# A change to a kernel

A Trainium2 kernel in Tile for eight cores. Each change is traced through the code before it is run; then its result is given, and at the end why.

## The inputs

From the reference program:

~~~python
kernel_name = 'mk_adj_preln_d4_adj_256_7b1ac9'
~~~

The reference program's inputs, by name, type and shape, before any split over the cores:

~~~text
x: bfloat16 [128, 128, 256]
adj: bfloat16 [128, 128]
L0_gnn_edge_bias: bfloat16 [128, 256]
L0_gnn_gate_weight: bfloat16 [256, 1]
L0_gnn_bias_gate: bfloat16 [128, 1]
L0_gnn_out_edge_bias: bfloat16 [128, 256]
L0_gnn_out_gate_weight: bfloat16 [256, 1]
L0_gnn_out_bias_gate: bfloat16 [128, 1]
L0_gnn_loop_gate: bfloat16 [256, 1]
L1_gnn_Wqkv: bfloat16 [256, 768]
L1_gnn_Wo: bfloat16 [256, 256]
L2_gnn_W1: bfloat16 [256, 512]
L2_gnn_W2: bfloat16 [512, 1024]
L2_gnn_W3: bfloat16 [1024, 256]
L3_gnn_W1: bfloat16 [512, 256]
L3_gnn_b1: bfloat16 [512]
L3_gnn_g1: bfloat16 [512]
L3_gnn_be1: bfloat16 [512]
L3_gnn_W2: bfloat16 [256, 512]
L3_gnn_b2: bfloat16 [256]
L3_gnn_g2: bfloat16 [256]
L3_gnn_be2: bfloat16 [256]
~~~

## The kernel

This version passes the check below.

~~~python
import concourse.bass as bass
import concourse.tile as tile
from concourse import mybir
from concourse.libnrt import PhysicalAddress, logical_to_physical_core_id
from concourse.replica_groups import get_dma_mask_from_physical
BF = mybir.dt.bfloat16
F32 = mybir.dt.float32
ALU = mybir.AluOpType
ACTF = mybir.ActivationFunctionType
AX = mybir.AxisListType
RG = [list(range(8))]
GB = 2
NG = 16 // GB
LA = 2
W = GB * 128
CPB = 512 // W
EPS = 1e-5
def input_shard_spec():
    return {"x": (("core_a", "core_b", "hbm"), None, None)}
def kernel(tc, ins, outs):
    nc = tc.nc
    x_in = ins["x"]
    out = outs[0]
    load = {"act": 0.0, "dve": 22000.0}
    def evict(dst, src, n, relu=False, eng=None, bf_src=False):
        ca = n / 1.2 + 51
        cd = n / 0.96 / (2 if bf_src else 1) + 65
        if eng is None:
            eng = "act" if load["act"] + ca <= load["dve"] + cd else "dve"
        if eng == "act":
            load["act"] += ca
            nc.scalar.activation(dst, src, ACTF.Relu if relu else ACTF.Copy)
        else:
            load["dve"] += cd
            if relu:
                nc.vector.tensor_scalar_max(dst, src, 0.0)
            else:
                nc.vector.tensor_copy(dst, src)
    cst = tc.alloc_tile_pool(name="cst", bufs=1)
    wp = tc.alloc_tile_pool(name="wp", bufs=1)
    xp = tc.alloc_tile_pool(name="xp", bufs=1)
    sm = tc.alloc_tile_pool(name="sm", bufs=4)
    wk = tc.alloc_tile_pool(name="wk", bufs=4)
    ps = tc.alloc_tile_pool(name="ps", bufs=1, space=bass.MemoryType.PSUM)
    banks = {"A": 3, "B": 2, "D": 2, "C": 1}
    def psf(name, tag="B"):
        return ps.tile([128, 512], F32, name=name, tag="ps" + tag, bufs=banks[tag])
    def psb(name, tag="B"):
        return ps.tile([128, 1024], BF, name=name, tag="ps" + tag, bufs=banks[tag])
    adj = cst.tile([128, 128], BF, name="adj")
    nc.sync.dma_start(out=adj[:], in_=ins["adj"][:, :])
    xg = []
    for g in range(NG):
        t = xp.tile([128, GB, 256], BF, name=f"x0_{g}")
        xg.append(t)
        src = x_in[g * GB:(g + 1) * GB, :, :].rearrange("b n d -> n b d")
        nc.sync.dma_start(out=t[:], in_=src)
        if g == 0:
            gw = cst.tile([128, 2, 3], BF, name="gw")
            for i, k in enumerate(["L0_gnn_gate_weight", "L0_gnn_out_gate_weight", "L0_gnn_loop_gate"]):
                nc.scalar.dma_start(out=gw[:, :, i:i + 1], in_=ins[k][:, :].rearrange("(k p) o -> p k o", p=128))
            gb = cst.tile([128, 3], BF, name="gb")
            nc.vector.memset(gb[:, 2:3], 0.0)
            nc.scalar.dma_start(out=gb[:, 0:1], in_=ins["L0_gnn_bias_gate"][:, :])
            nc.scalar.dma_start(out=gb[:, 1:2], in_=ins["L0_gnn_out_bias_gate"][:, :])
            eb = cst.tile([128, 2, 256], BF, name="eb")
            oeb = cst.tile([128, 2, 256], BF, name="oeb")
            for j in range(2):
                nc.scalar.dma_start(out=eb[:, j, :], in_=ins["L0_gnn_edge_bias"][:, :])
                nc.scalar.dma_start(out=oeb[:, j, :], in_=ins["L0_gnn_out_edge_bias"][:, :])
            wqkv = wp.tile([128, 2, 768], BF, name="wqkv")
            nc.sync.dma_start(out=wqkv[:], in_=ins["L1_gnn_Wqkv"][:, :].rearrange("(k p) n -> p k n", p=128))
            wo = wp.tile([128, 2, 256], BF, name="wo")
            nc.sync.dma_start(out=wo[:], in_=ins["L1_gnn_Wo"][:, :].rearrange("(k p) n -> p k n", p=128))
    w1 = wp.tile([128, 2, 512], BF, name="w1")
    nc.sync.dma_start(out=w1[:], in_=ins["L2_gnn_W1"][:, :].rearrange("(k p) n -> p k n", p=128))
    w2 = wp.tile([128, 4, 1024], BF, name="w2")
    nc.sync.dma_start(out=w2[:], in_=ins["L2_gnn_W2"][:, :].rearrange("(k p) n -> p k n", p=128))
    w3 = wp.tile([128, 8, 256], BF, name="w3")
    nc.sync.dma_start(out=w3[:], in_=ins["L2_gnn_W3"][:, :].rearrange("(k p) n -> p k n", p=128))
    f1 = wp.tile([128, 4, 256], BF, name="f1")
    nc.sync.dma_start(out=f1[:], in_=ins["L3_gnn_W1"][:, :].rearrange("(k p) n -> p k n", p=128))
    f2 = wp.tile([128, 2, 512], BF, name="f2")
    nc.sync.dma_start(out=f2[:], in_=ins["L3_gnn_W2"][:, :].rearrange("(k p) n -> p k n", p=128))
    gbe = cst.tile([128, 12], BF, name="gbe")
    for nm, o, w in (("L3_gnn_g1", 0, 4), ("L3_gnn_be1", 4, 4), ("L3_gnn_g2", 8, 2), ("L3_gnn_be2", 10, 2)):
        nc.scalar.dma_start(out=gbe[:, o:o + w], in_=ins[nm].rearrange("(c p) -> p c", p=128))
    identf = cst.tile([128, 128], F32, name="identf")
    nc.gpsimd.memset(identf[:], 0.0)
    nc.gpsimd.affine_select(out=identf[:], in_=identf[:], compare_op=ALU.not_equal, fill=1.0,
                            base=0, pattern=[[-1, 128]], channel_multiplier=1)
    ident = cst.tile([128, 128], BF, name="ident")
    nc.vector.tensor_copy(ident[:], identf[:])
    ones = cst.tile([128, 128], BF, name="ones")
    nc.vector.memset(ones[:], 1.0)
    mhalf = cst.tile([128, 8], F32, name="mhalf")
    nc.gpsimd.memset(mhalf[:], -0.5)
    gbef = cst.tile([128, 12], F32, name="gbef")
    nc.vector.tensor_copy(gbef[:], gbe[:])
    sel = {}
    for nj, w in ((8, 1.0 / 8.0), (4, 1.0 / (8 * 2048.0))):
        s = cst.tile([8 * nj, nj], F32, name=f"sel{nj}")
        nc.vector.tensor_reduce(
            out=s[:], in_=identf[:8 * nj, :8 * nj].rearrange("p (r j) -> p j r", j=nj), axis=AX.X, op=ALU.add)
        nc.vector.tensor_scalar_mul(s[:], s[:], w)
        sel[nj] = s
    def origin_times(a, b, name):
        m = cst.tile([128, 128], BF, name=name + "m")
        nc.vector.tensor_scalar(m[:], a, 0.0, None, op0=ALU.is_le)
        u = cst.tile([128, 128], BF, name=name + "u")
        nc.vector.scalar_tensor_tensor(out=u[:], in0=a, scalar=-1.0, in1=m[:], op0=ALU.add, op1=ALU.mult)
        r = cst.tile([128, 128], BF, name=name)
        nc.vector.scalar_tensor_tensor(out=r[:], in0=u[:], scalar=1.0, in1=b, op0=ALU.add, op1=ALU.mult)
        return r
    pt = psb("adjTp")
    nc.tensor.transpose(pt[:, 0:128], adj[:], ident[:])
    adjT = cst.tile([128, 128], BF, name="adjT")
    nc.vector.tensor_copy(adjT[:], pt[:, 0:128])
    ainT = origin_times(adjT[:], adjT[:], "ainT")
    aoutT = origin_times(adj[:], adjT[:], "aoutT")
    wT = cst.tile([128, 128], BF, name="wT")
    nc.vector.tensor_mul(wT[:], adjT[:], adjT[:])
    mask4 = cst.tile([128, 4, 128], BF, name="mask4")
    adj16 = cst.tile([128, 128], BF, name="adj16")
    nc.vector.tensor_scalar_mul(adj16[:], adj[:], 16.0)
    for j in range(4):
        nc.gpsimd.affine_select(out=mask4[:, j, :], in_=adj16[:], compare_op=ALU.is_ge, fill=-1e30,
                                base=0, pattern=[[-1, 128]], channel_multiplier=1)
    an = cst.tile([128, 128], F32, name="an")
    nc.vector.tensor_add(an[:], adj[:], identf[:])
    anT = cst.tile([128, 128], F32, name="anT")
    nc.vector.tensor_add(anT[:], adjT[:], identf[:])
    dg = cst.tile([128, 4], F32, name="dg")
    nc.vector.reduce_sum(out=dg[:, 0:1], in_=an[:], axis=AX.X)
    nc.vector.reduce_sum(out=dg[:, 1:2], in_=anT[:], axis=AX.X)
    dgs = cst.tile([128, 128], F32, name="dgs")
    nc.vector.tensor_mul(dgs[:], an[:], identf[:])
    nc.vector.reduce_sum(out=dg[:, 2:3], in_=dgs[:], axis=AX.X)
    nc.vector.tensor_add(dg[:, 0:1], dg[:, 0:1], dg[:, 1:2])
    nc.vector.tensor_sub(dg[:, 0:1], dg[:, 0:1], dg[:, 2:3])
    dinv = cst.tile([128, 1], F32, name="dinv")
    nc.gpsimd.tensor_tensor(dinv[:], dg[:, 0:1], mhalf[:, 0:1], ALU.pow)
    anb = cst.tile([128, 128], F32, name="anb")
    nc.vector.tensor_scalar_mul(anb[:], an[:], dinv[:])
    pt2 = psf("ahTp")
    nc.tensor.transpose(pt2[:, 0:128], anb[:], identf[:])
    ahT = cst.tile([128, 128], BF, name="ahT")
    nc.vector.tensor_scalar_mul(ahT[:], pt2[:, 0:128], dinv[:])
    wq3T = wp.tile([128, 2, 3, 256], BF, name="wq3T")
    for s in range(3):
        p = psb(f"wqT{s}")
        for jc in range(2):
            for kc in range(2):
                nc.tensor.transpose(p[:, jc * 256 + kc * 128: jc * 256 + kc * 128 + 128],
                                    wqkv[:, kc, s * 256 + jc * 128: s * 256 + jc * 128 + 128], ident[:])
        evict(wq3T[:, :, s, :], p[:, 0:512].rearrange("p (j c) -> p j c", j=2), 512, bf_src=True)
    amat = wp.tile([128, 2, 256], BF, name="amat")
    wvo = wp.tile([128, 2, 256], BF, name="wvo")
    pa = psf("pa")
    for cc in range(2):
        for jc in range(2):
            nc.tensor.matmul(pa[:, cc * 256:(cc + 1) * 256], lhsT=wq3T[:, jc, 0, cc * 128:(cc + 1) * 128],
                             rhs=wq3T[:, jc, 1, :], start=(jc == 0), stop=(jc == 1))
    evict(amat[:].rearrange("p a b -> p (a b)"), pa[:], 512)
    pv = psf("pv")
    for cc in range(2):
        for jc in range(2):
            nc.tensor.matmul(pv[:, cc * 256:(cc + 1) * 256], lhsT=wq3T[:, jc, 2, cc * 128:(cc + 1) * 128],
                             rhs=wo[:, jc, :], start=(jc == 0), stop=(jc == 1))
    evict(wvo[:].rearrange("p a b -> p (a b)"), pv[:], 512)
    f1T = wp.tile([128, 2, 512], BF, name="f1T")
    f2T = wp.tile([128, 4, 256], BF, name="f2T")
    def prep_l3():
        p = psb("f1Tp", "C")
        for dc in range(2):
            for hc in range(4):
                nc.tensor.transpose(p[:, dc * 512 + hc * 128: dc * 512 + hc * 128 + 128],
                                    f1[:, hc, dc * 128:(dc + 1) * 128], ident[:])
        evict(f1T[:].rearrange("p a b -> p (a b)"), p[:], 1024, bf_src=True)
        p = psb("f2Tp", "C")
        for hc in range(4):
            for oc in range(2):
                nc.tensor.transpose(p[:, hc * 256 + oc * 128: hc * 256 + oc * 128 + 128],
                                    f2[:, oc, hc * 128:(hc + 1) * 128], ident[:])
        evict(f2T[:].rearrange("p a b -> p (a b)"), p[:], 1024, bf_src=True)
    def layernorm_relu(x, nm):
        st = sm.tile([128, GB // 2, 2, 3], F32, name="st_" + nm, tag="st" + nm[0])
        for pr in range(GB // 2):
            nc.vector.bn_stats(out=st[:, pr, :, :].rearrange("p a b -> p (a b)"),
                               in_=x[:, 2 * pr:2 * pr + 2, :].rearrange("p b d -> p d b"))
            load["dve"] += 600
        ve = sm.tile([128, GB], F32, name="ve_" + nm, tag="ve" + nm[0])
        nc.gpsimd.tensor_scalar(ve[:], st[:].rearrange("p a b c -> p (a b) c")[:, :, 2], 1.0 / 256.0, EPS,
                                op0=ALU.mult, op1=ALU.add)
        rs = sm.tile([128, GB], F32, name="rs_" + nm, tag="rs" + nm[0])
        nc.gpsimd.tensor_tensor(rs[:], ve[:], mhalf[:, 0:GB], ALU.pow)
        h = wk.tile([128, GB, 256], BF, name="h_" + nm, tag="h" + nm[0])
        for b in range(GB):
            nc.vector.tensor_scalar(h[:, b, :], x[:, b, :], st[:, b // 2, b % 2, 1:2], rs[:, b:b + 1],
                                    op0=ALU.subtract, op1=ALU.mult)
        nc.vector.tensor_scalar_max(h[:], h[:], 0.0)
        load["dve"] += GB * 252 + GB * 67 + 65
        return h
    def transpose_h(h, nm, pst="B"):
        p = psb("hTp_" + nm, pst)
        pv_ = p[:, 0:2 * W].rearrange("p (c b n) -> p c b n", c=2, b=GB)
        for b in range(GB):
            for c in range(2):
                nc.tensor.transpose(pv_[:, c, b, :], h[:, b, c * 128:(c + 1) * 128], ident[:])
        hT = wk.tile([128, 2, W], BF, name="hT_" + nm, tag="hT" + nm[0])
        evict(hT[:].rearrange("p c n -> p (c n)"), p[:, 0:2 * W], 2 * W, bf_src=True)
        return hT
    def agg_T(h, mT, nch, nm, tag, pst):
        r = wk.tile([128, nch, W], BF, name="ag_" + nm, tag=tag)
        for c0 in range(0, nch, CPB):
            p = psf("agp_" + nm, pst)
            for c in range(c0, c0 + CPB):
                for b in range(GB):
                    o = (c - c0) * W + b * 128
                    nc.tensor.matmul(p[:, o:o + 128], lhsT=h[:, b, c * 128:(c + 1) * 128], rhs=mT[:],
                                     start=True, stop=True)
            evict(r[:, c0:c0 + CPB, :].rearrange("p c n -> p (c n)"), p[:], 512)
        return r
    def linear_T(dst, wgt, src, nk, nm, pst, relu=False, hook=None):
        nm_ = dst.shape[1]
        for m0 in range(0, nm_, CPB):
            p = psf(nm, pst)
            for m in range(m0, m0 + CPB):
                o = (m - m0) * W
                for k in range(nk):
                    nc.tensor.matmul(p[:, o:o + W], lhsT=wgt[:, k, m * 128:(m + 1) * 128], rhs=src[:, k, :],
                                     start=(k == 0), stop=(k == nk - 1))
            if hook:
                hook(m0, p)
            if CPB == 1:
                evict(dst[:, m0, :], p[:], 512, relu=relu)
            else:
                evict(dst[:, m0:m0 + CPB, :], p[:].rearrange("p (c n) -> p c n", c=CPB), 512, relu=relu)
    h3T = xp.tile([128, 4, NG * W], BF, name="h3T")
    bst = cst.tile([128, 2, NG, 2, 3], F32, name="bst")
    def layer0(g, x):
        h = layernorm_relu(x, f"a{g}")
        hT = transpose_h(h, f"a{g}")
        pg = psf(f"pg{g}")
        for b in range(GB):
            o = pg[:, b * 4:b * 4 + 3]
            for k in range(2):
                nc.tensor.matmul(o, lhsT=hT[:, k, b * 128:(b + 1) * 128], rhs=gw[:, k, :], start=(k == 0), stop=False)
            nc.tensor.matmul(o, lhsT=ident[:], rhs=gb[:], start=False, stop=True)
        gt = sm.tile([128, GB, 3], F32, name=f"gt{g}", tag="gt")
        nc.scalar.activation(gt[:], pg[:, 0:4 * GB].rearrange("p (b f) -> p b f", f=4)[:, :, 0:3], ACTF.Tanh, scale=0.5)
        gs = sm.tile([128, GB, 3], F32, name=f"gs{g}", tag="gs")
        nc.gpsimd.tensor_scalar(gs[:], gt[:], 0.5, 0.5, op0=ALU.mult, op1=ALU.add)
        u = wk.tile([128, GB, 256], BF, name=f"u{g}", tag="u")
        for pr in range(GB // 2):
            pin = psf(f"pin{g}")
            nc.tensor.matmul(pin[:], lhsT=ainT[:], rhs=h[:, 2 * pr:2 * pr + 2, :].rearrange("p b d -> p (b d)"),
                             start=True, stop=False)
            nc.tensor.matmul(pin[:], lhsT=ident[:], rhs=eb[:].rearrange("p b d -> p (b d)"), start=False, stop=True)
            pou = psf(f"pou{g}")
            nc.tensor.matmul(pou[:], lhsT=aoutT[:], rhs=h[:, 2 * pr:2 * pr + 2, :].rearrange("p b d -> p (b d)"),
                             start=True, stop=False)
            nc.tensor.matmul(pou[:], lhsT=ident[:], rhs=oeb[:].rearrange("p b d -> p (b d)"), start=False, stop=True)
            for b in (2 * pr, 2 * pr + 1):
                q = (b % 2) * 256
                nc.vector.tensor_scalar_mul(u[:, b, :], h[:, b, :], gs[:, b, 2:3])
                nc.vector.scalar_tensor_tensor(out=u[:, b, :], in0=pin[:, q:q + 256], scalar=gs[:, b, 0:1],
                                               in1=u[:, b, :], op0=ALU.mult, op1=ALU.add)
                nc.vector.scalar_tensor_tensor(out=u[:, b, :], in0=pou[:, q:q + 256], scalar=gs[:, b, 1:2],
                                               in1=u[:, b, :], op0=ALU.mult, op1=ALU.add)
        nc.vector.scalar_tensor_tensor(out=x[:], in0=u[:], scalar=0.0, in1=x[:], op0=ALU.max, op1=ALU.add)
        load["dve"] += GB * (192 + 392 * 2) + GB * 267 + 65
    def layer1(g, x):
        h = layernorm_relu(x, f"b{g}")
        hT = transpose_h(h, f"b{g}", "D")
        tT = wk.tile([128, 2, W], BF, name=f"tT{g}", tag="tT")
        linear_T(tT, amat, hT, 2, f"tTp{g}", "D")
        sc = psf(f"sc{g}", "D")
        nc.tensor.matmul(sc[:, 0:W], lhsT=ident[:], rhs=mask4[:, 0:GB, :].rearrange("p b s -> p (b s)"),
                         start=True, stop=False)
        for b in range(GB):
            for k in range(2):
                nc.tensor.matmul(sc[:, b * 128:(b + 1) * 128], lhsT=tT[:, k, b * 128:(b + 1) * 128],
                                 rhs=hT[:, k, b * 128:(b + 1) * 128], start=False, stop=(b == GB - 1 and k == 1))
        v = wk.tile([128, GB, 256], BF, name=f"v{g}", tag="v")
        for pr in range(GB // 2):
            p = psf(f"vp{g}", "D")
            for j in range(2):
                b = 2 * pr + j
                for k in range(2):
                    nc.tensor.matmul(p[:, j * 256:(j + 1) * 256], lhsT=hT[:, k, b * 128:(b + 1) * 128],
                                     rhs=wvo[:, k, :], start=(k == 0), stop=(k == 1))
            evict(v[:, 2 * pr:2 * pr + 2, :].rearrange("p b d -> p (b d)"), p[:], 512)
        mx = sm.tile([128, GB], F32, name=f"mx{g}", tag="mx")
        nc.vector.tensor_reduce(out=mx[:], in_=sc[:, 0:W].rearrange("p (b s) -> p b s", b=GB), axis=AX.X, op=ALU.max)
        nb = sm.tile([128, GB], F32, name=f"nb{g}", tag="nb")
        nc.vector.tensor_scalar_mul(nb[:], mx[:], -1.0 / 16.0)
        p_ = wk.tile([128, GB, 128], BF, name=f"p{g}", tag="p")
        rsum = sm.tile([128, GB], F32, name=f"rsum{g}", tag="rsum")
        for b in range(GB):
            nc.scalar.activation(p_[:, b, :], sc[:, b * 128:(b + 1) * 128], ACTF.Exp, bias=nb[:, b:b + 1],
                                 scale=1.0 / 16.0, accum_out=rsum[:, b:b + 1])
        load["act"] += GB * 344
        rinv = sm.tile([128, GB], F32, name=f"rinv{g}", tag="rinv")
        nc.vector.reciprocal(rinv[:], rsum[:])
        pp = psb(f"pTp{g}", "D")
        for b in range(GB):
            nc.tensor.transpose(pp[:, b * 128:(b + 1) * 128], p_[:, b, :], ident[:])
        pT = wk.tile([128, W], BF, name=f"pT{g}", tag="pT")
        evict(pT[:], pp[:, 0:W], W, bf_src=True)
        for pr in range(GB // 2):
            py = psf(f"py{g}", "D")
            for j in range(2):
                b = 2 * pr + j
                nc.tensor.matmul(py[:, j * 256:(j + 1) * 256], lhsT=pT[:, b * 128:(b + 1) * 128], rhs=v[:, b, :],
                                 start=True, stop=True)
            for j in range(2):
                b = 2 * pr + j
                nc.vector.scalar_tensor_tensor(out=x[:, b, :], in0=py[:, j * 256:(j + 1) * 256],
                                               scalar=rinv[:, b:b + 1], in1=x[:, b, :], op0=ALU.mult, op1=ALU.add)
        load["dve"] += GB * 133 + 265 + GB * 392
    def layer2(g, x):
        h = layernorm_relu(x, f"c{g}")
        aT = agg_T(h, wT, 2, f"c{g}", "aTc", "A")
        h1 = wk.tile([128, GB, 512], BF, name=f"h1_{g}", tag="h1")
        for b in range(GB):
            p = psf(f"h1p{g}", "A")
            for k in range(2):
                nc.tensor.matmul(p[:], lhsT=aT[:, k, b * 128:(b + 1) * 128], rhs=w1[:, k, :],
                                 start=(k == 0), stop=(k == 1))
            evict(h1[:, b, :], p[:], 512, relu=True)
        a2 = agg_T(h1, wT, 4, f"d{g}", "a2", "A")
        h2T = wk.tile([128, 8, W], BF, name=f"h2T{g}", tag="h2T")
        linear_T(h2T, w2, a2, 4, f"h2p{g}", "A", relu=True)
        su = wk.tile([128, GB, 256], BF, name=f"su{g}", tag="su")
        for pr in range(GB // 2):
            p = psf(f"sup{g}", "A")
            for j in range(2):
                b = 2 * pr + j
                for k in range(8):
                    nc.tensor.matmul(p[:, j * 256:(j + 1) * 256], lhsT=h2T[:, k, b * 128:(b + 1) * 128],
                                     rhs=w3[:, k, :], start=(k == 0), stop=(k == 7))
            evict(su[:, 2 * pr:2 * pr + 2, :].rearrange("p b d -> p (b d)"), p[:], 512)
        for pr in range(GB // 2):
            p = psf(f"x3p{g}", "A")
            sl = slice(2 * pr, 2 * pr + 2)
            nc.tensor.matmul(p[:], lhsT=wT[:], rhs=su[:, sl, :].rearrange("p b d -> p (b d)"), start=True, stop=True)
            nc.vector.tensor_add(x[:, sl, :].rearrange("p b d -> p (b d)"), p[:],
                                 x[:, sl, :].rearrange("p b d -> p (b d)"))
            load["dve"] += 600
    def layer3a(g, x):
        h = layernorm_relu(x, f"d{g}")
        aT = agg_T(h, ahT, 2, f"e{g}", "aTe", "C")
        def stats(m, p):
            nc.vector.bn_stats(out=bst[:, m // 2, g, :, :].rearrange("p c s -> p (c s)"),
                               in_=p[:].rearrange("p (c n) -> p n c", c=2))
            load["dve"] += 600
        linear_T(h3T[:, :, g * W:(g + 1) * W], f1T, aT, 2, f"h3p{g}", "C", hook=stats)
    for g in range(LA):
        layer0(g, xg[g])
        layer1(g, xg[g])
    for g in range(NG + 1):
        if g == 1:
            prep_l3()
        if g >= 1:
            layer3a(g - 1, xg[g - 1])
        if g + LA < NG:
            layer0(g + LA, xg[g + LA])
            layer1(g + LA, xg[g + LA])
        if g < NG:
            layer2(g, xg[g])
    x3s = xg
    def exchange(st, nj, nm):
        p = psf("xp_" + nm)
        nc.tensor.transpose(p[:nj, 0:128], st, identf[:])
        mine = sm.tile([nj, 128], F32, name="mine_" + nm)
        nc.vector.tensor_copy(mine[:], p[:nj, 0:128])
        recv = sm.tile([8 * nj, 128], F32, name="recv_" + nm)
        with tc.collective(replica_groups=RG, shared_outs=[recv[:]], sems=1) as cc:
            inc = cc.remote_dma_broadcast_einops(recv[:], mine[:], remote_sem=cc.sems[0],
                                                 repeat="R j f -> S (R j) f")
            cc.wait_inc(cc.sems[0], inc, acquire=[recv[:]])
        p2 = psf("xq_" + nm)
        nc.tensor.matmul(p2[:, 0:nj], lhsT=recv[:], rhs=sel[nj][:], start=True, stop=True)
        r = sm.tile([128, nj], F32, name="tot_" + nm)
        nc.vector.tensor_copy(r[:], p2[:, 0:nj])
        return r
    def affine(mean, ex2, gam, bet, w, nm):
        v = sm.tile([128, w], F32, name="v_" + nm)
        nc.vector.tensor_mul(v[:], mean, mean)
        nc.vector.tensor_sub(v[:], ex2, v[:])
        nc.vector.tensor_scalar(v[:], v[:], 0.0, EPS, op0=ALU.max, op1=ALU.add)
        r = sm.tile([128, w], F32, name="r_" + nm)
        nc.gpsimd.tensor_tensor(r[:], v[:], mhalf[:, 0:w], ALU.pow)
        s = sm.tile([128, w], F32, name="s_" + nm)
        nc.vector.tensor_mul(s[:], r[:], gam)
        t = sm.tile([128, w], F32, name="t_" + nm)
        nc.vector.tensor_mul(t[:], mean, s[:])
        nc.vector.tensor_sub(t[:], bet, t[:])
        return s, t
    mv = sm.tile([128, 4, 2], F32, name="mv")
    for m in range(4):
        nc.vector.bn_aggr(out=mv[:, m, :], in_=bst[:, m // 2, :, m % 2, :])
    st1 = sm.tile([128, 2, 4], F32, name="st1")
    nc.vector.tensor_copy(st1[:, 0, :], mv[:, :, 0])
    sq1 = sm.tile([128, 4], F32, name="sq1")
    nc.vector.tensor_mul(sq1[:], mv[:, :, 0], mv[:, :, 0])
    nc.vector.tensor_add(st1[:, 1, :], mv[:, :, 1], sq1[:])
    tot1 = exchange(st1[:].rearrange("p a b -> p (a b)"), 8, "bn1")
    s1, t1 = affine(tot1[:, 0:4], tot1[:, 4:8], gbef[:, 0:4], gbef[:, 4:8], 4, "bn1")
    hb = h3T
    osb = xp.tile([128, 16, 2, 130], BF, name="osb")
    nc.gpsimd.memset(osb[:, :, :, 128:130], 1.0)
    gram = [psf("gram0", "D"), psf("gram1", "D")]
    for q in range(8):
        sl = slice(q * 256, (q + 1) * 256)
        for m in range(4):
            if m % 2 == 0:
                nc.scalar.activation(hb[:, m, sl], h3T[:, m, sl], ACTF.Relu, bias=t1[:, m:m + 1], scale=s1[:, m:m + 1])
            else:
                nc.vector.tensor_scalar(h3T[:, m, sl], h3T[:, m, sl], s1[:, m:m + 1], t1[:, m:m + 1],
                                        op0=ALU.mult, op1=ALU.add)
                nc.vector.tensor_scalar_max(hb[:, m, sl], h3T[:, m, sl], 0.0)
        p = psf(f"op{q}", "AB"[q % 2])
        for j in range(2):
            b = 2 * q + j
            for k in range(4):
                nc.tensor.matmul(p[:, j * 256:(j + 1) * 256], lhsT=hb[:, k, b * 128:(b + 1) * 128],
                                 rhs=f2T[:, k, :], start=(k == 0), stop=(k == 3))
        if q % 2 == 0:
            nc.scalar.copy(osb[:, 2 * q:2 * q + 2, :, 0:128], p[:].rearrange("p (b c f) -> p b c f", b=2, c=2))
        else:
            nc.vector.tensor_copy(osb[:, 2 * q:2 * q + 2, :, 0:128], p[:].rearrange("p (b c f) -> p b c f", b=2, c=2))
        for b in (2 * q, 2 * q + 1):
            for c in range(2):
                nc.tensor.matmul(gram[c][:, 0:129], lhsT=osb[:, b, c, 0:128], rhs=osb[:, b, c, 0:129],
                                 start=(b == 0), stop=(b == 15))
    st2 = sm.tile([128, 4], F32, name="st2")
    for c in range(2):
        nc.vector.tensor_copy(st2[:, c:c + 1], gram[c][:, 128:129])
        dgm = sm.tile([128, 128], F32, name="dgm", tag="dgm")
        nc.vector.scalar_tensor_tensor(out=dgm[:], in0=gram[c][:, 0:128], scalar=1.0, in1=identf[:],
                                       op0=ALU.mult, op1=ALU.mult, accum_out=st2[:, 2 + c:3 + c])
    tot2 = exchange(st2[:], 4, "bn2")
    s2, t2 = affine(tot2[:, 0:2], tot2[:, 2:4], gbef[:, 8:10], gbef[:, 10:12], 2, "bn2")
    pst = psf("pst")
    for i, v in enumerate((s2, t2)):
        for c in range(2):
            d = sm.tile([128, 128], BF, name="dst", tag="dst")
            nc.vector.tensor_scalar_mul(d[:], ident[:], v[:, c:c + 1])
            nc.tensor.matmul(pst[:, i * 256 + c * 128:i * 256 + c * 128 + 128], lhsT=ones[:], rhs=d[:],
                             start=True, stop=True)
    stb = sm.tile([128, 2, 256], BF, name="stb")
    nc.scalar.copy(stb[:].rearrange("p a b -> p (a b)"), pst[:])
    ysb = xp.tile([128, 16, 256], BF, name="ysb")
    sw = stb[:, 0, :].rearrange("p (c f) -> p c f", c=2)
    for b in range(16):
        g, j = divmod(b, GB)
        ob = osb[:, b, :, 0:128]
        nc.vector.tensor_mul(ob, ob, sw)
        xb = x3s[g][:, j, :]
        nc.vector.tensor_add(xb, xb, stb[:, 1, :])
        nc.vector.tensor_add(ysb[:, b, :].rearrange("p (c f) -> p c f", c=2), xb.rearrange("p (c f) -> p c f", c=2), ob)
    wk.release()
    fin = tc.alloc_tile_pool(name="fin", bufs=1)
    NC = 4
    every = fin.tile([128, NC, 7, 1024], BF, name="every")
    with tc.collective(replica_groups=RG, shared_outs=[every[:]], sems=NC) as cc:
        for arm in tc.SwitchCoreId([mybir.EngineType.Pool, mybir.EngineType.SP], n=128):
            rank = arm.logical % 8
            base = arm.logical - rank
            phys = [logical_to_physical_core_id(base + r) for r in range(8)]
            masks = [get_dma_mask_from_physical(phys[r], phys[0]) for r in range(8)]
            if rank != 0:
                pa = PhysicalAddress.from_phys(phys[0])
                for g in range(NC):
                    cc.remote_dma(every[:, g, rank - 1, :], ysb[:, g * 4:g * 4 + 4, :].rearrange("p b d -> p (b d)"),
                                  remote_sem=cc.sems[g], pid=pa.pnc, routing_id=pa.rid, dma_engine_mask=masks[rank])
            else:
                cc.wait_entry_barrier(synchronizes=[])
                inc = sum(m.bit_count() for m in masks[1:])
                for g in range(NC):
                    nc.sync.dma_start(out=out[g * 4:(g + 1) * 4, :, :].rearrange("b n d -> n b d"),
                                      in_=ysb[:, g * 4:(g + 1) * 4, :])
                for g in range(NC):
                    cc.wait_inc(cc.sems[g], inc, acquire=[every[:, g, :, :]])
                    for r in range(1, 8):
                        nc.sync.dma_start(
                            out=out[r * 16 + g * 4:r * 16 + (g + 1) * 4, :, :].rearrange("b n d -> n b d"),
                            in_=every[:, g, r - 1, :].rearrange("p (b d) -> p b d", b=4))
    fin.release()
    ps.release()
    sm.release()
    xp.release()
    wp.release()
    cst.release()
~~~

## The check

Each version is built for the chip and then run in the instruction-level simulator with its race detector on. The run must end, and the outputs must be finite and agree with the reference within bounds. A version can fail by a data race, a semaphore race, a deadlock, NaN or inf, wrong values, a read of memory that it has not written, or a refusal by the build. The simulator fills memory that was never written with NaN and refuses most reads of bytes that still belong to an earlier tile. Tile gives a tile its slot at its first write; tiles of one tag take their slots in the order in which the code first writes them, while other ready work may be reordered; a deadlock over slots is found when the kernel is built. The race detector takes semaphore waits and drains, with what follows from them, as order. Queue order serves between TensorE's matmuls and transposes, except in the row-tile case below; on another engine it does not order a compute instruction's write after an earlier compute instruction's read, whatever the distance. It also counts as data races, when nothing orders them, two engines on one PSUM bank and 32-partition quadrant, reads included; two matmuls from different row tiles of one tiling mode into one bank and quadrant; and two Pool instructions in which different Q7 cores both read or both write the same 16 partitions, the cores being counted from each operand's start partition. A wait on an engine's compute instruction covers its earlier compute instructions. Most reads of SBUF or PSUM bytes last written under another tensor's name are refused, padding included.

## Change 1, to the kernel above

~~~diff
--- before.py
+++ after.py
@@ -42,49 +42,48 @@
     sm = tc.alloc_tile_pool(name="sm", bufs=4)
     wk = tc.alloc_tile_pool(name="wk", bufs=4)
     ps = tc.alloc_tile_pool(name="ps", bufs=1, space=bass.MemoryType.PSUM)
-    banks = {"A": 3, "B": 2, "D": 2, "C": 1}
+    banks = {"A": 3, "B": 3, "C": 2}
     def psf(name, tag="B"):
         return ps.tile([128, 512], F32, name=name, tag="ps" + tag, bufs=banks[tag])
     def psb(name, tag="B"):
         return ps.tile([128, 1024], BF, name=name, tag="ps" + tag, bufs=banks[tag])
-    adj = cst.tile([128, 128], BF, name="adj")
-    nc.sync.dma_start(out=adj[:], in_=ins["adj"][:, :])
     xg = []
-    for g in range(NG):
+    def load_x(g):
         t = xp.tile([128, GB, 256], BF, name=f"x0_{g}")
         xg.append(t)
-        src = x_in[g * GB:(g + 1) * GB, :, :].rearrange("b n d -> n b d")
-        nc.sync.dma_start(out=t[:], in_=src)
-        if g == 0:
-            gw = cst.tile([128, 2, 3], BF, name="gw")
-            for i, k in enumerate(["L0_gnn_gate_weight", "L0_gnn_out_gate_weight", "L0_gnn_loop_gate"]):
-                nc.scalar.dma_start(out=gw[:, :, i:i + 1], in_=ins[k][:, :].rearrange("(k p) o -> p k o", p=128))
-            gb = cst.tile([128, 3], BF, name="gb")
-            nc.vector.memset(gb[:, 2:3], 0.0)
-            nc.scalar.dma_start(out=gb[:, 0:1], in_=ins["L0_gnn_bias_gate"][:, :])
-            nc.scalar.dma_start(out=gb[:, 1:2], in_=ins["L0_gnn_out_bias_gate"][:, :])
-            eb = cst.tile([128, 2, 256], BF, name="eb")
-            oeb = cst.tile([128, 2, 256], BF, name="oeb")
-            for j in range(2):
-                nc.scalar.dma_start(out=eb[:, j, :], in_=ins["L0_gnn_edge_bias"][:, :])
-                nc.scalar.dma_start(out=oeb[:, j, :], in_=ins["L0_gnn_out_edge_bias"][:, :])
-            wqkv = wp.tile([128, 2, 768], BF, name="wqkv")
-            nc.sync.dma_start(out=wqkv[:], in_=ins["L1_gnn_Wqkv"][:, :].rearrange("(k p) n -> p k n", p=128))
-            wo = wp.tile([128, 2, 256], BF, name="wo")
-            nc.sync.dma_start(out=wo[:], in_=ins["L1_gnn_Wo"][:, :].rearrange("(k p) n -> p k n", p=128))
-    w1 = wp.tile([128, 2, 512], BF, name="w1")
-    nc.sync.dma_start(out=w1[:], in_=ins["L2_gnn_W1"][:, :].rearrange("(k p) n -> p k n", p=128))
-    w2 = wp.tile([128, 4, 1024], BF, name="w2")
-    nc.sync.dma_start(out=w2[:], in_=ins["L2_gnn_W2"][:, :].rearrange("(k p) n -> p k n", p=128))
-    w3 = wp.tile([128, 8, 256], BF, name="w3")
-    nc.sync.dma_start(out=w3[:], in_=ins["L2_gnn_W3"][:, :].rearrange("(k p) n -> p k n", p=128))
-    f1 = wp.tile([128, 4, 256], BF, name="f1")
-    nc.sync.dma_start(out=f1[:], in_=ins["L3_gnn_W1"][:, :].rearrange("(k p) n -> p k n", p=128))
-    f2 = wp.tile([128, 2, 512], BF, name="f2")
-    nc.sync.dma_start(out=f2[:], in_=ins["L3_gnn_W2"][:, :].rearrange("(k p) n -> p k n", p=128))
+        nc.sync.dma_start(out=t[:], in_=x_in[g * GB:(g + 1) * GB, :, :].rearrange("b n d -> n b d"))
+    def load_w(name, key, k, n):
+        t = wp.tile([128, k, n], BF, name=name)
+        nc.sync.dma_start(out=t[:], in_=ins[key][:, :].rearrange("(k p) n -> p k n", p=128))
+        return t
+    load_x(0)
+    adj = cst.tile([128, 128], BF, name="adj")
+    nc.scalar.dma_start(out=adj[:], in_=ins["adj"][:, :])
+    gw = cst.tile([128, 2, 3], BF, name="gw")
+    gb = cst.tile([128, 3], BF, name="gb")
+    for i, k in enumerate(["L0_gnn_gate_weight", "L0_gnn_out_gate_weight", "L0_gnn_loop_gate"]):
+        nc.scalar.dma_start(out=gw[:, :, i:i + 1], in_=ins[k][:, :].rearrange("(k p) o -> p k o", p=128))
+    nc.gpsimd.dma_start(out=gb[:, 0:1], in_=ins["L0_gnn_bias_gate"][:, :])
+    nc.gpsimd.dma_start(out=gb[:, 1:2], in_=ins["L0_gnn_out_bias_gate"][:, :])
+    eb = cst.tile([128, 2, 256], BF, name="eb")
+    nc.scalar.dma_start(out=eb[:, 0, :], in_=ins["L0_gnn_edge_bias"][:, :])
+    nc.scalar.dma_start(out=eb[:, 1, :], in_=ins["L0_gnn_out_edge_bias"][:, :])
+    load_x(1)
+    wqkv = load_w("wqkv", "L1_gnn_Wqkv", 2, 768)
+    wo = load_w("wo", "L1_gnn_Wo", 2, 256)
+    load_x(2)
+    w1 = load_w("w1", "L2_gnn_W1", 2, 512)
+    load_x(3)
+    w2 = load_w("w2", "L2_gnn_W2", 4, 1024)
+    w3 = load_w("w3", "L2_gnn_W3", 8, 256)
+    load_x(4)
+    f1 = load_w("f1", "L3_gnn_W1", 4, 256)
+    f2 = load_w("f2", "L3_gnn_W2", 2, 512)
+    for g in range(5, NG):
+        load_x(g)
     gbe = cst.tile([128, 12], BF, name="gbe")
     for nm, o, w in (("L3_gnn_g1", 0, 4), ("L3_gnn_be1", 4, 4), ("L3_gnn_g2", 8, 2), ("L3_gnn_be2", 10, 2)):
-        nc.scalar.dma_start(out=gbe[:, o:o + w], in_=ins[nm].rearrange("(c p) -> p c", p=128))
+        nc.sync.dma_start(out=gbe[:, o:o + w], in_=ins[nm].rearrange("(c p) -> p c", p=128))
     identf = cst.tile([128, 128], F32, name="identf")
     nc.gpsimd.memset(identf[:], 0.0)
     nc.gpsimd.affine_select(out=identf[:], in_=identf[:], compare_op=ALU.not_equal, fill=1.0,
@@ -95,15 +94,6 @@
     nc.vector.memset(ones[:], 1.0)
     mhalf = cst.tile([128, 8], F32, name="mhalf")
     nc.gpsimd.memset(mhalf[:], -0.5)
-    gbef = cst.tile([128, 12], F32, name="gbef")
-    nc.vector.tensor_copy(gbef[:], gbe[:])
-    sel = {}
-    for nj, w in ((8, 1.0 / 8.0), (4, 1.0 / (8 * 2048.0))):
-        s = cst.tile([8 * nj, nj], F32, name=f"sel{nj}")
-        nc.vector.tensor_reduce(
-            out=s[:], in_=identf[:8 * nj, :8 * nj].rearrange("p (r j) -> p j r", j=nj), axis=AX.X, op=ALU.add)
-        nc.vector.tensor_scalar_mul(s[:], s[:], w)
-        sel[nj] = s
     def origin_times(a, b, name):
         m = cst.tile([128, 128], BF, name=name + "m")
         nc.vector.tensor_scalar(m[:], a, 0.0, None, op0=ALU.is_le)
@@ -120,32 +110,12 @@
     aoutT = origin_times(adj[:], adjT[:], "aoutT")
     wT = cst.tile([128, 128], BF, name="wT")
     nc.vector.tensor_mul(wT[:], adjT[:], adjT[:])
-    mask4 = cst.tile([128, 4, 128], BF, name="mask4")
+    mask4 = cst.tile([128, GB, 128], BF, name="mask4")
     adj16 = cst.tile([128, 128], BF, name="adj16")
     nc.vector.tensor_scalar_mul(adj16[:], adj[:], 16.0)
-    for j in range(4):
+    for j in range(GB):
         nc.gpsimd.affine_select(out=mask4[:, j, :], in_=adj16[:], compare_op=ALU.is_ge, fill=-1e30,
                                 base=0, pattern=[[-1, 128]], channel_multiplier=1)
-    an = cst.tile([128, 128], F32, name="an")
-    nc.vector.tensor_add(an[:], adj[:], identf[:])
-    anT = cst.tile([128, 128], F32, name="anT")
-    nc.vector.tensor_add(anT[:], adjT[:], identf[:])
-    dg = cst.tile([128, 4], F32, name="dg")
-    nc.vector.reduce_sum(out=dg[:, 0:1], in_=an[:], axis=AX.X)
-    nc.vector.reduce_sum(out=dg[:, 1:2], in_=anT[:], axis=AX.X)
-    dgs = cst.tile([128, 128], F32, name="dgs")
-    nc.vector.tensor_mul(dgs[:], an[:], identf[:])
-    nc.vector.reduce_sum(out=dg[:, 2:3], in_=dgs[:], axis=AX.X)
-    nc.vector.tensor_add(dg[:, 0:1], dg[:, 0:1], dg[:, 1:2])
-    nc.vector.tensor_sub(dg[:, 0:1], dg[:, 0:1], dg[:, 2:3])
-    dinv = cst.tile([128, 1], F32, name="dinv")
-    nc.gpsimd.tensor_tensor(dinv[:], dg[:, 0:1], mhalf[:, 0:1], ALU.pow)
-    anb = cst.tile([128, 128], F32, name="anb")
-    nc.vector.tensor_scalar_mul(anb[:], an[:], dinv[:])
-    pt2 = psf("ahTp")
-    nc.tensor.transpose(pt2[:, 0:128], anb[:], identf[:])
-    ahT = cst.tile([128, 128], BF, name="ahT")
-    nc.vector.tensor_scalar_mul(ahT[:], pt2[:, 0:128], dinv[:])
     wq3T = wp.tile([128, 2, 3, 256], BF, name="wq3T")
     for s in range(3):
         p = psb(f"wqT{s}")
@@ -170,7 +140,36 @@
     evict(wvo[:].rearrange("p a b -> p (a b)"), pv[:], 512)
     f1T = wp.tile([128, 2, 512], BF, name="f1T")
     f2T = wp.tile([128, 4, 256], BF, name="f2T")
+    ahT = cst.tile([128, 128], BF, name="ahT")
+    gbef = cst.tile([128, 12], F32, name="gbef")
+    sel = {}
     def prep_l3():
+        an = cst.tile([128, 128], F32, name="an")
+        nc.vector.tensor_add(an[:], adj[:], identf[:])
+        anT = cst.tile([128, 128], F32, name="anT")
+        nc.vector.tensor_add(anT[:], adjT[:], identf[:])
+        dg = cst.tile([128, 4], F32, name="dg")
+        nc.vector.reduce_sum(out=dg[:, 0:1], in_=an[:], axis=AX.X)
+        nc.vector.reduce_sum(out=dg[:, 1:2], in_=anT[:], axis=AX.X)
+        dgs = cst.tile([128, 128], F32, name="dgs")
+        nc.vector.tensor_mul(dgs[:], an[:], identf[:])
+        nc.vector.reduce_sum(out=dg[:, 2:3], in_=dgs[:], axis=AX.X)
+        nc.vector.tensor_add(dg[:, 0:1], dg[:, 0:1], dg[:, 1:2])
+        nc.vector.tensor_sub(dg[:, 0:1], dg[:, 0:1], dg[:, 2:3])
+        dinv = cst.tile([128, 1], F32, name="dinv")
+        nc.gpsimd.tensor_tensor(dinv[:], dg[:, 0:1], mhalf[:, 0:1], ALU.pow)
+        anb = cst.tile([128, 128], F32, name="anb")
+        nc.vector.tensor_scalar_mul(anb[:], an[:], dinv[:])
+        pt2 = psf("ahTp", "C")
+        nc.tensor.transpose(pt2[:, 0:128], anb[:], identf[:])
+        nc.vector.tensor_scalar_mul(ahT[:], pt2[:, 0:128], dinv[:])
+        nc.vector.tensor_copy(gbef[:], gbe[:])
+        for nj, w in ((8, 1.0 / 8.0), (4, 1.0 / (8 * 2048.0))):
+            s = cst.tile([8 * nj, nj], F32, name=f"sel{nj}")
+            nc.vector.tensor_reduce(
+                out=s[:], in_=identf[:8 * nj, :8 * nj].rearrange("p (r j) -> p j r", j=nj), axis=AX.X, op=ALU.add)
+            nc.vector.tensor_scalar_mul(s[:], s[:], w)
+            sel[nj] = s
         p = psb("f1Tp", "C")
         for dc in range(2):
             for hc in range(4):
@@ -220,6 +219,7 @@
                     nc.tensor.matmul(p[:, o:o + 128], lhsT=h[:, b, c * 128:(c + 1) * 128], rhs=mT[:],
                                      start=True, stop=True)
             evict(r[:, c0:c0 + CPB, :].rearrange("p c n -> p (c n)"), p[:], 512)
+            yield
         return r
     def linear_T(dst, wgt, src, nk, nm, pst, relu=False, hook=None):
         nm_ = dst.shape[1]
@@ -236,10 +236,12 @@
                 evict(dst[:, m0, :], p[:], 512, relu=relu)
             else:
                 evict(dst[:, m0:m0 + CPB, :], p[:].rearrange("p (c n) -> p c n", c=CPB), 512, relu=relu)
+            yield
     h3T = xp.tile([128, 4, NG * W], BF, name="h3T")
     bst = cst.tile([128, 2, NG, 2, 3], F32, name="bst")
     def layer0(g, x):
         h = layernorm_relu(x, f"a{g}")
+        yield
         hT = transpose_h(h, f"a{g}")
         pg = psf(f"pg{g}")
         for b in range(GB):
@@ -252,15 +254,18 @@
         gs = sm.tile([128, GB, 3], F32, name=f"gs{g}", tag="gs")
         nc.gpsimd.tensor_scalar(gs[:], gt[:], 0.5, 0.5, op0=ALU.mult, op1=ALU.add)
         u = wk.tile([128, GB, 256], BF, name=f"u{g}", tag="u")
+        yield
         for pr in range(GB // 2):
             pin = psf(f"pin{g}")
             nc.tensor.matmul(pin[:], lhsT=ainT[:], rhs=h[:, 2 * pr:2 * pr + 2, :].rearrange("p b d -> p (b d)"),
                              start=True, stop=False)
-            nc.tensor.matmul(pin[:], lhsT=ident[:], rhs=eb[:].rearrange("p b d -> p (b d)"), start=False, stop=True)
+            for j in range(2):
+                nc.tensor.matmul(pin[:, j * 256:(j + 1) * 256], lhsT=ident[:], rhs=eb[:, 0, :], start=False, stop=(j == 1))
             pou = psf(f"pou{g}")
             nc.tensor.matmul(pou[:], lhsT=aoutT[:], rhs=h[:, 2 * pr:2 * pr + 2, :].rearrange("p b d -> p (b d)"),
                              start=True, stop=False)
-            nc.tensor.matmul(pou[:], lhsT=ident[:], rhs=oeb[:].rearrange("p b d -> p (b d)"), start=False, stop=True)
+            for j in range(2):
+                nc.tensor.matmul(pou[:, j * 256:(j + 1) * 256], lhsT=ident[:], rhs=eb[:, 1, :], start=False, stop=(j == 1))
             for b in (2 * pr, 2 * pr + 1):
                 q = (b % 2) * 256
                 nc.vector.tensor_scalar_mul(u[:, b, :], h[:, b, :], gs[:, b, 2:3])
@@ -272,44 +277,49 @@
         load["dve"] += GB * (192 + 392 * 2) + GB * 267 + 65
     def layer1(g, x):
         h = layernorm_relu(x, f"b{g}")
-        hT = transpose_h(h, f"b{g}", "D")
+        yield
+        hT = transpose_h(h, f"b{g}", "B")
+        yield
         tT = wk.tile([128, 2, W], BF, name=f"tT{g}", tag="tT")
-        linear_T(tT, amat, hT, 2, f"tTp{g}", "D")
-        sc = psf(f"sc{g}", "D")
+        yield from linear_T(tT, amat, hT, 2, f"tTp{g}", "B")
+        sc = psf(f"sc{g}", "B")
         nc.tensor.matmul(sc[:, 0:W], lhsT=ident[:], rhs=mask4[:, 0:GB, :].rearrange("p b s -> p (b s)"),
                          start=True, stop=False)
         for b in range(GB):
             for k in range(2):
                 nc.tensor.matmul(sc[:, b * 128:(b + 1) * 128], lhsT=tT[:, k, b * 128:(b + 1) * 128],
                                  rhs=hT[:, k, b * 128:(b + 1) * 128], start=False, stop=(b == GB - 1 and k == 1))
+        mx = sm.tile([128, GB], F32, name=f"mx{g}", tag="mx")
+        nc.vector.tensor_reduce(out=mx[:], in_=sc[:, 0:W].rearrange("p (b s) -> p b s", b=GB), axis=AX.X, op=ALU.max)
+        nb = sm.tile([128, GB], F32, name=f"nb{g}", tag="nb")
+        nc.vector.tensor_scalar_mul(nb[:], mx[:], -1.0 / 16.0)
+        p_ = wk.tile([128, GB, 128], BF, name=f"p{g}", tag="p")
+        rsum = sm.tile([128, GB], F32, name=f"rsum{g}", tag="rsum")
+        for b in range(GB):
+            nc.scalar.activation(p_[:, b, :], sc[:, b * 128:(b + 1) * 128], ACTF.Exp, bias=nb[:, b:b + 1],
+                                 scale=1.0 / 16.0, accum_out=rsum[:, b:b + 1])
+        load["act"] += GB * 344
+        rinv = sm.tile([128, GB], F32, name=f"rinv{g}", tag="rinv")
+        nc.vector.reciprocal(rinv[:], rsum[:])
+        yield
         v = wk.tile([128, GB, 256], BF, name=f"v{g}", tag="v")
         for pr in range(GB // 2):
-            p = psf(f"vp{g}", "D")
+            p = psf(f"vp{g}", "B")
             for j in range(2):
                 b = 2 * pr + j
                 for k in range(2):
                     nc.tensor.matmul(p[:, j * 256:(j + 1) * 256], lhsT=hT[:, k, b * 128:(b + 1) * 128],
                                      rhs=wvo[:, k, :], start=(k == 0), stop=(k == 1))
             evict(v[:, 2 * pr:2 * pr + 2, :].rearrange("p b d -> p (b d)"), p[:], 512)
-        mx = sm.tile([128, GB], F32, name=f"mx{g}", tag="mx")
-        nc.vector.tensor_reduce(out=mx[:], in_=sc[:, 0:W].rearrange("p (b s) -> p b s", b=GB), axis=AX.X, op=ALU.max)
-        nb = sm.tile([128, GB], F32, name=f"nb{g}", tag="nb")
-        nc.vector.tensor_scalar_mul(nb[:], mx[:], -1.0 / 16.0)
-        p_ = wk.tile([128, GB, 128], BF, name=f"p{g}", tag="p")
-        rsum = sm.tile([128, GB], F32, name=f"rsum{g}", tag="rsum")
-        for b in range(GB):
-            nc.scalar.activation(p_[:, b, :], sc[:, b * 128:(b + 1) * 128], ACTF.Exp, bias=nb[:, b:b + 1],
-                                 scale=1.0 / 16.0, accum_out=rsum[:, b:b + 1])
-        load["act"] += GB * 344
-        rinv = sm.tile([128, GB], F32, name=f"rinv{g}", tag="rinv")
-        nc.vector.reciprocal(rinv[:], rsum[:])
-        pp = psb(f"pTp{g}", "D")
+        yield
+        pp = psb(f"pTp{g}", "B")
         for b in range(GB):
             nc.tensor.transpose(pp[:, b * 128:(b + 1) * 128], p_[:, b, :], ident[:])
         pT = wk.tile([128, W], BF, name=f"pT{g}", tag="pT")
         evict(pT[:], pp[:, 0:W], W, bf_src=True)
+        yield
         for pr in range(GB // 2):
-            py = psf(f"py{g}", "D")
+            py = psf(f"py{g}", "B")
             for j in range(2):
                 b = 2 * pr + j
                 nc.tensor.matmul(py[:, j * 256:(j + 1) * 256], lhsT=pT[:, b * 128:(b + 1) * 128], rhs=v[:, b, :],
@@ -321,7 +331,8 @@
         load["dve"] += GB * 133 + 265 + GB * 392
     def layer2(g, x):
         h = layernorm_relu(x, f"c{g}")
-        aT = agg_T(h, wT, 2, f"c{g}", "aTc", "A")
+        yield
+        aT = yield from agg_T(h, wT, 2, f"c{g}", "aTc", "A")
         h1 = wk.tile([128, GB, 512], BF, name=f"h1_{g}", tag="h1")
         for b in range(GB):
             p = psf(f"h1p{g}", "A")
@@ -329,9 +340,10 @@
                 nc.tensor.matmul(p[:], lhsT=aT[:, k, b * 128:(b + 1) * 128], rhs=w1[:, k, :],
                                  start=(k == 0), stop=(k == 1))
             evict(h1[:, b, :], p[:], 512, relu=True)
-        a2 = agg_T(h1, wT, 4, f"d{g}", "a2", "A")
+        yield
+        a2 = yield from agg_T(h1, wT, 4, f"d{g}", "a2", "A")
         h2T = wk.tile([128, 8, W], BF, name=f"h2T{g}", tag="h2T")
-        linear_T(h2T, w2, a2, 4, f"h2p{g}", "A", relu=True)
+        yield from linear_T(h2T, w2, a2, 4, f"h2p{g}", "A", relu=True)
         su = wk.tile([128, GB, 256], BF, name=f"su{g}", tag="su")
         for pr in range(GB // 2):
             p = psf(f"sup{g}", "A")
@@ -340,7 +352,10 @@
                 for k in range(8):
                     nc.tensor.matmul(p[:, j * 256:(j + 1) * 256], lhsT=h2T[:, k, b * 128:(b + 1) * 128],
                                      rhs=w3[:, k, :], start=(k == 0), stop=(k == 7))
+                if j == 0:
+                    yield
             evict(su[:, 2 * pr:2 * pr + 2, :].rearrange("p b d -> p (b d)"), p[:], 512)
+            yield
         for pr in range(GB // 2):
             p = psf(f"x3p{g}", "A")
             sl = slice(2 * pr, 2 * pr + 2)
@@ -350,25 +365,44 @@
             load["dve"] += 600
     def layer3a(g, x):
         h = layernorm_relu(x, f"d{g}")
-        aT = agg_T(h, ahT, 2, f"e{g}", "aTe", "C")
-        def stats(m, p):
-            nc.vector.bn_stats(out=bst[:, m // 2, g, :, :].rearrange("p c s -> p (c s)"),
-                               in_=p[:].rearrange("p (c n) -> p n c", c=2))
+        yield
+        aT = yield from agg_T(h, ahT, 2, f"e{g}", "aTe", "C")
+        for m0 in range(0, 4, 2):
+            p = psf(f"h3p{g}", "C")
+            for m in (m0, m0 + 1):
+                for k in range(2):
+                    nc.tensor.matmul(p[:, (m - m0) * W:(m - m0 + 1) * W], lhsT=f1T[:, k, m * 128:(m + 1) * 128],
+                                     rhs=aT[:, k, :], start=(k == 0), stop=(k == 1))
+            dst = h3T[:, m0:m0 + 2, g * W:(g + 1) * W]
+            evict(dst, p[:].rearrange("p (c n) -> p c n", c=2), 512, eng="act")
+            nc.vector.bn_stats(out=bst[:, m0 // 2, g, :, :].rearrange("p c s -> p (c s)"),
+                               in_=dst.rearrange("p c n -> p n c"))
             load["dve"] += 600
-        linear_T(h3T[:, :, g * W:(g + 1) * W], f1T, aT, 2, f"h3p{g}", "C", hook=stats)
-    for g in range(LA):
-        layer0(g, xg[g])
-        layer1(g, xg[g])
-    for g in range(NG + 1):
-        if g == 1:
+            yield
+    streams = {}
+    def step(kind, g, n=1):
+        if not 0 <= g < NG:
+            return
+        if (kind, g) not in streams:
+            streams[kind, g] = {"0": layer0, "1": layer1, "2": layer2, "3": layer3a}[kind](g, xg[g])
+        for _ in range(n):
+            next(streams[kind, g], None)
+    period = [
+        ("2", 0), ("2", 1), ("1", 2), ("3", -1), ("0", 3),
+        ("2", 0), ("1", 2),
+        ("2", 0), ("2", 1), ("1", 2), ("1", 2), ("0", 3),
+        ("2", 0), ("2", 1), ("3", -1), ("1", 2), ("0", 3),
+        ("2", 0), ("3", -1), ("1", 2), ("2", 1),
+        ("2", 0), ("2", 1), ("3", -1), ("1", 3),
+        ("2", 0),
+    ]
+    for g in range(-3, NG + 1):
+        if g == 0:
             prep_l3()
-        if g >= 1:
-            layer3a(g - 1, xg[g - 1])
-        if g + LA < NG:
-            layer0(g + LA, xg[g + LA])
-            layer1(g + LA, xg[g + LA])
-        if g < NG:
-            layer2(g, xg[g])
+        for kind, o in period:
+            step(kind, g + o)
+    for k, v in streams.items():
+        assert next(v, "end") == "end", k
     x3s = xg
     def exchange(st, nj, nm):
         p = psf("xp_" + nm)
@@ -411,7 +445,7 @@
     hb = h3T
     osb = xp.tile([128, 16, 2, 130], BF, name="osb")
     nc.gpsimd.memset(osb[:, :, :, 128:130], 1.0)
-    gram = [psf("gram0", "D"), psf("gram1", "D")]
+    gram = [psf("gram0", "B"), psf("gram1", "B")]
     for q in range(8):
         sl = slice(q * 256, (q + 1) * 256)
         for m in range(4):
@@ -421,7 +455,7 @@
                 nc.vector.tensor_scalar(h3T[:, m, sl], h3T[:, m, sl], s1[:, m:m + 1], t1[:, m:m + 1],
                                         op0=ALU.mult, op1=ALU.add)
                 nc.vector.tensor_scalar_max(hb[:, m, sl], h3T[:, m, sl], 0.0)
-        p = psf(f"op{q}", "AB"[q % 2])
+        p = psf(f"op{q}", "AC"[q % 2])
         for j in range(2):
             b = 2 * q + j
             for k in range(4):
~~~

### Trace

1. Diff by hunk.
 - Banks: A3/B2/D2/C1 becomes A3/B3/C2, and tag D goes.
 - Loads: `load_x` and `load_w` replace the inline loop. adj moves to the scalar queue and the `gb` columns to gpsimd. `eb` now holds both edge biases and `oeb` goes. The line `nc.vector.memset(gb[:, 2:3], 0.0)` goes. gbe moves to sync.
 - `gbef`, `sel` and the an..ahT chain move into `prep_l3`, with `ahTp` on tag C. `mask4` shrinks to GB slices.
 - `agg_T`, `linear_T` and layers 0 to 3a become generators. The pin/pou bias becomes two half-bank matmuls. Layer1 moves from D to B and runs softmax before v. Layer3a evicts first and takes bn_stats from SBUF.
 - `streams`, `step` and `period` replace the main loops. gram moves to B, and op{q} alternates A/C.

2. PSUM space. 3+3+2 = 8 banks, and each tile is 2 KiB ([128,512] F32 or [128,1024] BF). That is all 8 banks, as with 3+2+2+1. No caller of tag D is left: transpose_h in layer1 passes "B", as do tTp, sc, vp, pTp, py and gram. `banks[tag]` raises no KeyError.

3. Loads: who writes each byte that is read? `t[:]` in `load_x` and `load_w` is written whole. adj is written whole. `gw[:, :, i:i + 1]` for i = 0, 1, 2 covers all three columns. `eb[:, 0, :]` and `eb[:, 1, :]` cover both rows. xg is appended in the order 0, 1, 2, 3, 4, then 5..7, so xg[g] has the right index.

4. gb is [128, 3]. The writes after the change are `nc.gpsimd.dma_start(out=gb[:, 0:1], ...)` and `nc.gpsimd.dma_start(out=gb[:, 1:2], ...)`. Does anything else write column 2? Searching the changed text: the memset in the removed block was its only writer, and no added line names `gb[:, 2:3]`, `gb[:]` or a third DMA into it. The remaining memsets go to identf, ones, mhalf and osb. Column 2 is therefore unwritten.

5. Is column 2 read? In layer0, between the two hunks and so unaltered, stands `nc.tensor.matmul(o, lhsT=ident[:], rhs=gb[:], start=False, stop=True)` with `o = pg[:, b * 4:b * 4 + 3]`. The moving operand is all three columns. First trip: g = -3, ("0", 3) starts layer0(0); its second step issues this matmul for b = 0 and b = 1, with o at columns 0:3 and 4:7. Column 2 is read on every partition. cst is the first pool, with bufs=1 and a distinct name per tile, so no earlier tile supplies those bytes; they hold the NaN fill.

6. Does the NaN matter downstream? The product with ident sums NaN over 128 partitions into pg column 2. Tanh covers `[:, :, 0:3]`, gs takes it, and `tensor_scalar_mul(u[:, b, :], h[:, b, :], gs[:, b, 2:3])` spreads it into all of u. The final layer0 line, with max 0.0 and the add of x, does not reliably hide it. The illegal read itself comes before all of that.

7. The build comes before any run, so could it fail earlier over slots? Step counts per stream follow.
 - layer0 has 2 yields, so 3 steps; the period has ("0", 3) three times.
 - layer1 yields after the norm, after hT, once in linear_T (shape[1] = 2, CPB = 2), after softmax, after v and after pT: 6 yields, 7 steps. The period has one ("1", 3) and six ("1", 2).
 - layer2 yields 1 + 1 + 1 + 2 + 4 + 2 = 11, so 12 steps: five ("2", 1) and seven ("2", 0).
 - layer3a yields 1 + 1 + 2 = 4, with four ("3", -1). The fifth `next`, in the assert loop, returns "end".

8. Is x handed over in order? First trip, g = -3: layer0(0) finishes at its third ("0", 3), and ("1", 3) comes after it. Middle trip, g = 2: ("2", 1) starts layer2(3), whose layer1 finished in trip 1 at offset 2. Layer3a(1) starts after layer2(1) ended in trip 1. Last trip, g = 8: only layer3a(7) acts, since `0 <= g < NG` drops the rest. prep_l3 runs at g = 0, and layer3a(0) at g = 1, so ahT, f1T, gbef and sel are filled in time.

9. Is any PSUM tile held across a yield? Only sup, with `if j == 0: yield`. It holds one A bank of three, while layer2(g+1) in between uses agp, h1p and agp tiles that are evicted in their own step. No cycle arises: those evictions do not need sup's slot. B tiles (pg, pin, pou, sc and the rest) are written and read within one step. gram holds two B banks while op{q} uses A and C; the bn2 exchange's xp tile takes the third. wk and sm keep four slots per tag, and at most two g of one layer are open.

10. Half-bank bias: pin's `start=True` matmul covers 512 columns and so sets the bits everywhere. The two matmuls of 256 columns with start=False then add, as the Trainium skill's PSUM page states for set bits. pou is alike. bn_stats now reads bf16 SBUF after the ACT evict, a dependency through h3T that Tile tracks. The operands are legal.

11. Weighing. Steps 2, 3 and 7 to 10 leave no fault, so a refusal by the build is not expected. Step 5 is certain on every schedule: the matmul reads gb column 2, which nothing writes. The NaN of step 6 is only its consequence and comes later, though a check that sees only values would report it as NaN. The forecast is a read of memory never written, met in layer0(0).

Verdict before the run: it reads memory that it has not written, or goes out of bounds (chance of passing: 3 in 100).

### Result

The version read memory that it had not written, or went out of bounds.

~~~text
concourse.bass_interp.WorkerFailure: Worker process crashed during simulation: 1 (exit code 1), 2 (exit code 1), 4 (exit code 1), 5 (exit code 1), 6 (exit code 1), 7 (exit code 1), 8 (exit code 1)
Worker 1 raised RuntimeError: Attempt to read data for sbuf tensor gb_117 (id: 9) accessed memory that's partially uninitialized
(The other workers' errors are in this exception's `raised`, and on stderr.)
~~~

## Trying a fix

Steps 4 and 5 found this fault: the tensor `gb_117` of the message is the tile `gb`, whose column 2 lost its memset while the gate matmul with `rhs=gb[:]` still reads all three columns. Worker 1 is one of the seven workers listed.

~~~diff
--- before.py
+++ after.py
@@ -62,4 +62,5 @@
     gw = cst.tile([128, 2, 3], BF, name="gw")
     gb = cst.tile([128, 3], BF, name="gb")
+    nc.vector.memset(gb[:, 2:3], 0.0)
     for i, k in enumerate(["L0_gnn_gate_weight", "L0_gnn_out_gate_weight", "L0_gnn_loop_gate"]):
         nc.scalar.dma_start(out=gw[:, :, i:i + 1], in_=ins[k][:, :].rearrange("(k p) o -> p k o", p=128))
~~~

The memset writes column 2 and the two gpsimd DMAs write columns 0 and 1, so every byte that `rhs=gb[:]` reads is written, and the loop gate gets a zero bias as before. Tile makes the matmul wait for all three writers. No space is added. What remains is a second fault hidden behind the first, in the generator order, the half-bank bias matmuls or the strided bn_stats from SBUF; steps 7 to 10 hold, so this weighs little. Chance of passing: 88 in 100.

The patched version passed the check.

The run confirms the cause and that the patch cures it: the loop gate's bias has a writer again. One changed line is undone, and nothing the change set out to do is given up. The forecast's "steps 7 to 10 hold" is too broad, as one clause of step 9 is false. The pass covers the reordering, bank and bias hunks together, not each alone, and the patched version was not run on a chip.

## Why change 1 failed

The check fails most reads of memory that the version has not written, and a tile counts column by column: two written columns do not cover a third. A whole-tile `rhs` of a matmul needs a writer for each column it names. Before the change, the memset placed just ahead of the two bias DMAs supplied that writer.

The code gives a chip nothing better. The matmul would add whatever bytes lie there to the loop gate's input, so a nonzero leftover can shift the gate.

The trace in hindsight. Steps 4 and 5 decided it: they found the missing writer and the reading matmul.

Step 9 is false in "layer2(g+1) in between uses agp, h1p and agp tiles". Between the fifth and sixth ("2", 0), which bracket the yield inside sup, the period has one ("2", 1), the fourth; it uses a single agp tile. The h1p step is the third ("2", 1), before sup starts. The conclusion that no cycle arises stands.

The patched version keeps the new period, banks and half-bank bias, and it built and passed. That answers the slot, ordering and bias doubts of steps 7 to 10 for this check.

To carry over. When a change rewrites a block of loads, list each removed write, memsets included, and compare the bytes still written with those that the instructions left in place read.
